# A change to a kernel

A Trainium2 kernel in Tile for eight cores. Each change is traced through the code before it is run; then its result is given, and at the end why.

## The inputs

From the reference program:

~~~python
kernel_name = 'mk_adaln_d1_jaxref_r4_da4f79'
~~~

The reference program's inputs, by name, type and shape, before any split over the cores:

~~~text
L0_attn_x: bfloat16 [4, 512, 512]
L0_attn_W_qkv: bfloat16 [1536, 512]
L0_attn_b_qkv: bfloat16 [1536]
L0_attn_W_out: bfloat16 [512, 512]
L0_attn_b_out: bfloat16 [512]
L0_ffn_Wg: bfloat16 [8, 512, 512]
L0_ffn_Wu: bfloat16 [8, 512, 512]
L0_ffn_Wd: bfloat16 [8, 512, 512]
L0_ffn_Ga: bfloat16 [2, 512, 64]
L0_ffn_Gb: bfloat16 [2, 64, 512]
L0_ffn_Ua: bfloat16 [2, 512, 64]
L0_ffn_Ub: bfloat16 [2, 64, 512]
L0_ffn_Da: bfloat16 [2, 512, 64]
L0_ffn_Db: bfloat16 [2, 64, 512]
L0_ffn_Wr: bfloat16 [512, 8]
L0_ffn_temperature: bfloat16 [1]
L0_c: bfloat16 [4, 512]
L0_wmod: bfloat16 [512, 3072]
~~~

## The kernel

This version passes the check below. Lines that stand in the diff are not repeated here, as marked.

~~~python
import math
import ml_dtypes
import numpy as np
from concourse import bass, mybir
from concourse.libnrt import get_dma_mask_from_physical, logical_to_physical_core_id, PhysicalAddress
F32 = mybir.dt.float32
BF = mybir.dt.bfloat16
F16 = mybir.dt.float16
ALU = mybir.AluOpType
ACT = mybir.ActivationFunctionType
AX = mybir.AxisListType
GROUPS = [list(range(8))]
def input_shard_spec():
    return {
        "L0_attn_x": (("core_a", "core_b"), None, None),
        "L0_c": (("core_a", "core_b"), None),
        "L0_attn_W_qkv": ("hbm", None),
        "L0_attn_b_qkv": ("hbm",),
    }
def _rank_pa(arm, r):
    base = arm.logical - arm.logical % 8
    phys = logical_to_physical_core_id(base + r, arm.node_id_4, trn_type="TRN2")
    return PhysicalAddress.from_phys(phys, node_id=arm.node_id_4)
def kernel(tc, ins, outs):
    nc = tc.nc
    out = outs[0]
    V, S, P, T = nc.vector, nc.scalar, nc.gpsimd, nc.tensor
    x = ins["L0_attn_x"]
    wq = ins["L0_attn_W_qkv"]
    bq = ins["L0_attn_b_qkv"]
    wo = ins["L0_attn_W_out"]
    bo = ins["L0_attn_b_out"]
    wmod = ins["L0_wmod"]
    cin = ins["L0_c"]
    pos = np.arange(512)[None, :]
    fr = 1.0 / 10000.0 ** (np.arange(0, 32, 2, dtype=np.float32) / 32)
    th = (fr.astype(np.float32)[:, None] * pos.astype(np.float32))
    cs, sn = np.cos(th), np.sin(th)
    cos32 = np.concatenate([cs, cs], 0)
    sin32 = np.concatenate([-sn, sn], 0)
    cosf = np.tile(cos32, (4, 1)).astype(np.float32)
    sinf = np.tile(sin32, (4, 1)).astype(np.float32)
    small = np.zeros((128, 16), np.float32)
    small[1, 0] = small[4, 0] = 1.0
    small[:, 1] = -0.5
    cf = np.concatenate([cosf, sinf, np.eye(128, dtype=np.float32), small], 1)
    cb = np.zeros((128, 128 * 5 + 16), np.float32)
    cb[:, 0:128] = np.eye(128)
    cb[:, 128:256] = np.where(np.arange(128)[None, :] > np.arange(128)[:, None], -30000.0, 0.0)
    cb[0::32, 256:384] = 1.0
# ... lines 51 to 61 stand in the diff
        wk_cm = tc.sbuf_pool(name="wk1", bufs=2)
# ... lines 63 to 83 stand in the diff
        nc.scalar.dma_start(out=tmpb[:], in_=ins["L0_ffn_temperature"].rearrange("(a n) -> a n", a=1).broadcast_to([128, 1]))
        wrt = per.tile([128, 4, 8], BF, name="wrt")
        nc.scalar.dma_start(out=wrt[:], in_=ins["L0_ffn_Wr"].rearrange("(k p) e -> p k e", p=128))
        pid = nc.sync.partition_id()
        xo = per.tile([128, 2, 512], BF, name="xo")
        nc.sync.dma_start(out=xo[:], in_=x[0, bass.ds((pid % 2) * 256, 256), :].rearrange("(i p) d -> p i d", p=128))
        ga_n = per.tile([128, 2, 4, 64], BF, name="ga_n")
        ua_n = per.tile([128, 2, 4, 64], BF, name="ua_n")
        da_n = per.tile([128, 2, 4, 64], BF, name="da_n")
        gb_t = per.tile([64, 2, 512], BF, name="gb_t")
        ub_t = per.tile([64, 2, 512], BF, name="ub_t")
        db_t = per.tile([64, 2, 512], BF, name="db_t")
        for t_, n_ in ((ga_n, "Ga"), (ua_n, "Ua"), (da_n, "Da")):
            nc.sync.dma_start(out=t_[:], in_=ins["L0_ffn_" + n_].rearrange("e (k p) r -> p e k r", p=128))
        for t_, n_ in ((gb_t, "Gb"), (ub_t, "Ub"), (db_t, "Db")):
            nc.sync.dma_start(out=t_[:], in_=ins["L0_ffn_" + n_].rearrange("e r f -> r e f"))
        wts = {}
        def load_w(e, pool, eng):
            for n_ in ("Wg", "Wu", "Wd"):
                t_ = pool.tile([128, 4, 512], BF, name=f"{n_}{e}")
                eng.dma_start(out=t_[:], in_=ins["L0_ffn_" + n_][e].rearrange("(k p) f -> p k f", p=128))
                wts[n_, e] = t_[:]
        load_w(0, per, nc.sync)
        load_w(1, per, nc.sync)
        cosf_t, sinf_t = cft[:, 0:512], cft[:, 512:1024]
        idf, sml = cft[:, 1024:1152], cft[:, 1152:1168]
        idb, msk, sel = cbt[:, 0:128], cbt[:, 128:256], cbt[:, 256:384]
        selR, bsel = cbt[0:8, 384:512], cbt[0:1, 512:520]
        ones1 = per.tile([1, 128], BF, name="ones1")
# ... lines 113 to 120 stand in the diff
        gab = per.tile([128, 512], F32, name="gab")
        gbb = per.tile([128, 512], F32, name="gbb")
        ew = per.tile([128, 2, 8], F32, name="ew")
        if True:
            sg = at.tile([128, 4], F32, name="sg")
            S.activation(sg[:], ct[:], ACT.Tanh, scale=0.5)
            V.tensor_scalar(sg[:], sg[:], 0.5, 0.5, op0=ALU.mult, op1=ALU.add)
            sc = at.tile([128, 4], F32, name="sc")
            V.tensor_tensor(sc[:], sg[:], ct[:], op=ALU.mult)
            sc2 = at.tile([128, 4, 2], BF, name="sc2")
# ... lines 131 to 151 stand in the diff
            c8l = at1.tile([128, 4, 8], BF, name="c8l")
            V.memset(c8h[:], 0.0)
            V.memset(c8l[:], 0.0)
            for src, o in ((ca1[:], 0), (modc[:, 0, :], 3)):
                sb_ = src.unsqueeze(2).broadcast_to([128, 4, 3])
                V.tensor_copy(c8h[:, :, o:o + 3], sb_)
                V.tensor_tensor(c8l[:, :, o:o + 3], sb_, c8h[:, :, o:o + 3], op=ALU.subtract)
            st6 = at1.tile([128, 4, 6], F32, name="st6")
            mv = at.tile([128, 4, 2], F32, name="mv")
            for t in range(4):
                V.bn_stats(st6[:, t, :], xt[:, t, :])
                V.bn_aggr(mv[:, t, :], st6[:, t, :])
            ve = at.tile([128, 4], F32, name="ve")
            V.tensor_scalar(ve[:], mv[:, :, 1], 1e-5, None, op0=ALU.add)
            rst = at.tile([128, 4], F32, name="rst")
            P.tensor_tensor(rst[:], ve[:], sml[:, 1:2].broadcast_to([128, 4]), op=ALU.pow)
            std = at.tile([128, 4], F32, name="std")
            V.tensor_tensor(std[:], ve[:], rst[:], op=ALU.mult)
            ngm = at.tile([128, 4], F32, name="ngm")
            V.tensor_scalar(ngm[:], mv[:, :, 0], -1.0, None, op0=ALU.mult)
            f8 = at1.tile([128, 4, 8], BF, name="f8")
            for src, h0, h1, l0 in ((ngm, 0, 1, 2), (std, 3, 4, 5), (rst, 6, 6, 7)):
                V.tensor_copy(f8[:, :, h0], src[:])
                if h1 != h0:
                    V.tensor_copy(f8[:, :, h1], src[:])
                V.tensor_tensor(f8[:, :, l0], src[:], f8[:, :, h0], op=ALU.subtract)
            r8p = psT.tile([8, 512], BF, tag="t", name="r8p")
            for t in range(4):
                T.transpose(r8p[:, t * 128:(t + 1) * 128], f8[:, t, :], idb)
            rows8 = at1.tile([8, 512], BF, name="rows8")
            S.activation(rows8[:], r8p[:], ACT.Copy)
            rp = psA.tile([128, 512], F32, tag="a", name="rp")
            T.matmul(rp[:], selR, rows8[:], start=True, stop=True)
            cosR = at1.tile([128, 512], F32, name="cosR")
            sinR = at1.tile([128, 512], F32, name="sinR")
            V.tensor_tensor(cosR[:], rp[:], cosf_t, op=ALU.mult)
            V.tensor_tensor(sinR[:], rp[:], sinf_t, op=ALU.mult)
            xsh = [at1.tile([128, 512], BF, name=f"xsh{k}") for k in range(4)]
            xsl = [at1.tile([128, 512], BF, name=f"xsl{k}") for k in range(4)]
            for k in range(4):
                xp = psA.tile([128, 512], BF, tag="a", name="xp")
                for t in range(4):
                    T.transpose(xp[:, t * 128:(t + 1) * 128], xt[:, t, k * 128:(k + 1) * 128], idb)
                S.activation(xsh[k][:], xp[:], ACT.Copy, scale=ca1[:, k:k + 1])
                V.scalar_tensor_tensor(xsl[k][:], xp[:], ca1[:, k:k + 1], xsh[k][:], op0=ALU.mult, op1=ALU.subtract)
            wT = [at1.tile([128, 768], BF, name=f"wT{k}") for k in range(4)]
            for k in range(4):
                wp = psA.tile([128, 768], BF, tag="a", name="wp")
                for t in range(6):
                    T.transpose(wp[:, t * 128:(t + 1) * 128], wqn[:, t, k * 128:(k + 1) * 128], idb)
                S.activation(wT[k][:].rearrange("p (t h i) -> p t h i", t=3, h=8), wp[:].rearrange("p (h t i) -> p t h i", t=3, h=8), ACT.Copy)
            bqv = bqr[:].rearrange("p (h t i) -> p t h i", t=3, h=8)
            rowsC = at1.tile([8, 768], BF, name="rowsC")
            lv = sml[0:8, 0:1]
            lv2 = at.tile([8, 1], F32, name="lv2")
            V.tensor_scalar(lv2[:], lv, -2.0, 1.0, op0=ALU.mult, op1=ALU.add)
            for c0, c1 in ((0, 512), (512, 768)):
                up = psT.tile([8, 512], F32, tag="t", name="up")
                u_ = up[:, 0:c1 - c0]
                for k in range(4):
                    T.matmul(u_, c8h[:, k, :], wT[k][:, c0:c1], start=(k == 0), stop=False)
                    T.matmul(u_, c8l[:, k, :], wT[k][:, c0:c1], start=False, stop=False)
                T.matmul(u_, bsel, bqv[:, c0 // 256:c1 // 256], start=False, stop=True)
                uh = wk.tile([8, 512], BF, name="uh")
                S.activation(uh[:, 0:c1 - c0], u_, ACT.Copy)
                ut = wk.tile([8, 512], F32, name="ut")
                V.tensor_scalar(ut[:, 0:c1 - c0], uh[:, 0:c1 - c0], lv2[:], None, op0=ALU.mult)
# ... lines 219 to 226 stand in the diff
                for k in range(4):
                    T.matmul(pp[:], wT[k][:, hs], xsh[k][:], start=(k == 0), stop=False)
                    T.matmul(pp[:], wT[k][:, hs], xsl[k][:], start=False, stop=False)
                T.matmul(pp[:], rowsC[:, hs], rows8[:], start=False, stop=True)
                sh = wk.tile([128, 512], F32, tag="f2k", bufs=6, name="sh")
                V.stream_shuffle(sh[:], pp[:], swap)
                t1 = wk.tile([128, 512], F32, tag="f2k", bufs=6, name="t1")
                V.tensor_tensor(t1[:], pp[:], cosR[:], op=ALU.mult)
                t2 = wk.tile([128, 512], F32, tag="f2k", bufs=6, name="t2")
# ... lines 236 to 245 stand in the diff
                for k in range(4):
                    T.matmul(pp[:], xsh[k][:, ts], wT[k][:, 512:768], start=(k == 0), stop=False)
                    T.matmul(pp[:], xsl[k][:, ts], wT[k][:, 512:768], start=False, stop=False)
                T.matmul(pp[:], rows8[:, ts], rowsC[:, 512:768], start=False, stop=True)
# ... lines 250 to 340 stand in the diff
                V.tensor_scalar(sgn[:], modc[:, s_, :], 0.0, 2.0, op0=ALU.is_ge, op1=ALU.mult)
                V.tensor_scalar(sgn[:], sgn[:], -1.0, None, op0=ALU.add)
                ab = at.tile([128, 4], F32, name=f"ab{i_}")
                V.tensor_scalar(ab[:], modc[:, s_, :], -1.0, None, op0=ALU.mult)
                V.tensor_tensor(ab[:], ab[:], modc[:, s_, :], op=ALU.max)
                V.tensor_scalar(ab[:], ab[:], 0.25, None, op0=ALU.max)
                V.tensor_tensor(gcl[:, i_, :], ab[:], sgn[:], op=ALU.mult)
            onesf = at.tile([128, 128], F32, name="onesf")
            V.memset(onesf[:], 1.0)
            for i_, dst in ((0, gab), (1, gbb)):
                gp = psA.tile([128, 512], F32, tag="a", name="gp")
                for k in range(4):
                    dg = wk.tile([128, 128], F32, name="dg")
                    V.tensor_scalar(dg[:], idf, gcl[:, i_, k:k + 1], None, op0=ALU.mult)
                    T.matmul(gp[:, k * 128:(k + 1) * 128], onesf[:], dg[:], start=True, stop=True)
                S.activation(dst[:], gp[:], ACT.Copy)
            for k in range(4):
                wp = psA.tile([128, 512], BF, tag="a", name="wop")
# ... lines 359 to 374 stand in the diff
            cb1 = at.tile([128, 4], F32, name="cb1")
            V.tensor_scalar(cb1[:], modc[:, 4, :], 1.0, None, op0=ALU.add)
            for ib in range(2):
# ... lines 378 to 385 stand in the diff
                s6 = wk.tile([128, 6], F32, name="s6")
                V.bn_stats(s6[:], x1[:, ib, :])
                V.bn_aggr(mv2[:, ib, :], s6[:])
                V.tensor_scalar(ve2[:, ib:ib + 1], mv2[:, ib, 1:2], 1e-5, None, op0=ALU.add)
# ... lines 390 to 396 stand in the diff
                for k in range(4):
                    V.tensor_scalar(hf[:, k, :], tp[:, k * 128:(k + 1) * 128], cb1[:, k:k + 1], modc[:, 3, k:k + 1], op0=ALU.mult, op1=ALU.add)
                S.activation(h2h[:, :, isl], hf[:], ACT.Copy)
                V.tensor_tensor(h2l[:, :, isl], hf[:], h2h[:, :, isl], op=ALU.subtract)
            it = at.tile([128, 1], F32, name="it")
            V.tensor_copy(it[:], tmpb[:])
            V.reciprocal(it[:], it[:])
            lp = psT.tile([128, 2, 8], F32, tag="t", name="lp")
            for ib in range(2):
                isl = slice(ib * 128, ib * 128 + 128)
                for k in range(4):
                    T.matmul(lp[:, ib, :], h2h[:, k, isl], wrt[:, k, :], start=(k == 0), stop=False)
                    T.matmul(lp[:, ib, :], h2l[:, k, isl], wrt[:, k, :], start=False, stop=(k == 3))
            lg = at.tile([128, 2, 8], F32, name="lg")
            V.tensor_scalar(lg[:], lp[:], it[:], None, op0=ALU.mult)
            lo = 0.5 - math.log(4.0 / 3.0)
            llo = math.log(lo / (1.0 - lo))
            zn = at.tile([128, 2, 8], F32, name="zn")
            V.tensor_scalar(zn[:], lg[:], 0.0, None, op0=ALU.is_le)
            z2 = at.tile([128, 2, 8], F32, name="z2")
            V.tensor_scalar(z2[:], lg[:], llo, None, op0=ALU.is_ge)
            V.tensor_tensor(zn[:], zn[:], z2[:], op=ALU.mult)
            dd = at.tile([128, 2, 8], F32, name="dd")
            S.activation(dd[:], lg[:], ACT.Tanh, scale=0.5)
            V.tensor_scalar(dd[:], dd[:], 0.5, 0.5 - 1.0 / math.e, op0=ALU.mult, op1=ALU.add)
            S.activation(dd[:], dd[:], ACT.Abs)
            wz = at.tile([128, 2, 8], F32, name="wz")
            S.activation(wz[:], dd[:], ACT.Exp, scale=-10.0)
            V.tensor_tensor(wz[:], wz[:], zn[:], op=ALU.mult)
            fb = at.tile([128, 2, 8], F32, name="fb")
            S.activation(fb[:], dd[:], ACT.Exp, scale=-1.0 / 0.3)
            ws = at.tile([128, 2], F32, name="ws")
            V.reduce_sum(ws[:], wz[:], axis=AX.X)
            nz = at.tile([128, 2], F32, name="nz")
            V.tensor_scalar(nz[:], ws[:], 1e-8, None, op0=ALU.is_lt)
            fr_ = at.tile([128, 2, 8], F32, name="fr_")
            for ib in range(2):
                m8 = wk.tile([128, 8], F32, name="m8")
                V.max(m8[:], fb[:, ib, :])
                V.memset(m8[:, 2:8], -1.0)
                V.match_replace(fr_[:, ib, :], m8[:], fb[:, ib, :], 0.0)
            V.tensor_tensor(fb[:], fb[:], fr_[:], op=ALU.subtract)
            for ib in range(2):
                V.tensor_scalar(fb[:, ib, :], fb[:, ib, :], nz[:, ib:ib + 1], None, op0=ALU.mult)
                V.tensor_scalar(z2[:, ib, :], wz[:, ib, :], nz[:, ib:ib + 1], None, op0=ALU.mult)
            V.tensor_tensor(wz[:], wz[:], z2[:], op=ALU.subtract)
            V.tensor_tensor(wz[:], wz[:], fb[:], op=ALU.add)
            V.reduce_sum(ws[:], wz[:], axis=AX.X)
            V.tensor_scalar(ws[:], ws[:], 1e-8, None, op0=ALU.max)
            V.reciprocal(ws[:], ws[:])
            V.tensor_scalar(ws[:], ws[:], 0.5, None, op0=ALU.mult)
            for ib in range(2):
                V.tensor_scalar(ew[:, ib, :], wz[:, ib, :], ws[:, ib:ib + 1], None, op0=ALU.mult)
            for e in range(2):
                for an, bt, wt in ((ga_n, gb_t, "Wg"), (ua_n, ub_t, "Wu"), (da_n, db_t, "Wd")):
                    for k in range(4):
                        tp = psT.tile([64, 128], BF, tag="t", name="atp")
# ... lines 454 to 466 stand in the diff
                    for w_, p_ in ((wts["Wg", e], gp), (wts["Wu", e], up)):
                        for f in range(2):
# ... lines 469 to 504 stand in the diff
~~~

## The check

Each version is built for the chip and then run in the instruction-level simulator with its race detector on. The run must end, and the outputs must be finite and agree with the reference within bounds. A version can fail by a data race, a semaphore race, a deadlock, NaN or inf, wrong values, a read of memory that it has not written, or a refusal by the build. The simulator fills memory that was never written with NaN and refuses most reads of bytes that still belong to an earlier tile. Tile gives a tile its slot at its first write; tiles of one tag take their slots in the order in which the code first writes them, while other ready work may be reordered; a deadlock over slots is found when the kernel is built.

## Change 1, to the kernel above

~~~diff
--- before.py
+++ after.py
@@ -51,11 +51,14 @@
     cb[6:8, 384:512] = 1.0
     cb[0, 512 + 3:512 + 6] = 1.0
     cb[:, 528:656] = np.where(np.arange(128)[None, :] < np.arange(128)[:, None], -30000.0, 0.0)
+    dch = nc.inline_tensor(np.eye(128, dtype=np.float16), name="ch")
     dcf = nc.inline_tensor(cf, name="cf")
     dcb = nc.inline_tensor(cb.astype(ml_dtypes.bfloat16), name="cb")
-    with tc.sbuf_pool(name="per", bufs=1) as per, tc.psum_pool(name="psA", bufs=3) as psA, tc.psum_pool(name="psS", bufs=3) as psS, \
-            tc.psum_pool(name="psO", bufs=1) as psO, tc.psum_pool(name="psT", bufs=1) as psT:
-        wm = per.tile([128, 4, 6, 512], BF, name="wm")
+    with tc.sbuf_pool(name="per", bufs=1) as per, tc.psum_pool(name="psA", bufs=5) as psA, \
+            tc.psum_pool(name="psO", bufs=1) as psO, tc.psum_pool(name="psT", bufs=2) as psT, \
+            tc.sbuf_pool(name="at2", bufs=1) as at2:
+        wm25 = per.tile([128, 4, 4, 512], BF, name="wm25")
+        psS = psA
         at = per
         at1_cm = tc.sbuf_pool(name="at1", bufs=1)
         at1 = at1_cm.__enter__()
@@ -63,21 +66,25 @@
         wk = wk_cm.__enter__()
         xt = at1.tile([128, 4, 512], BF, name="xt")
         nc.sync.dma_start(out=xt[:], in_=x[0].rearrange("(t p) d -> p t d", p=128))
+        ct = per.tile([128, 4], BF, name="ct")
+        nc.scalar.dma_start(out=ct[:], in_=cin[0].rearrange("(k p) -> p k", p=128))
+        wm01 = at1.tile([128, 4, 2, 512], BF, name="wm01")
+        wmv = wmod.rearrange("(k p) (s c) -> p k s c", p=128, s=6)
+        nc.sync.dma_start(out=wm01[:], in_=wmv[:, :, 0:2, :])
         cbt = per.tile([128, 656], BF, name="cbt")
         nc.scalar.dma_start(out=cbt[:], in_=dcb[:, :])
-        ct = per.tile([128, 4], BF, name="ct")
-        nc.scalar.dma_start(out=ct[:], in_=cin[0].rearrange("(k p) -> p k", p=128))
-        wmv = wmod.rearrange("(k p) (s c) -> p k s c", p=128, s=6)
-        nc.sync.dma_start(out=wm[:, :, 0:2, :], in_=wmv[:, :, 0:2, :])
         wqn = at1.tile([128, 6, 512], BF, name="wqn")
         nc.scalar.dma_start(out=wqn[:], in_=wq.rearrange("(t p) d -> p t d", p=128))
         cft = per.tile([128, 1024 + 128 + 16], F32, name="cft")
         nc.sync.dma_start(out=cft[:], in_=dcf[:, :])
+        idht = per.tile([128, 128], F16, name="idht")
+        nc.scalar.dma_start(out=idht[:], in_=dch[:, :])
+        idh = idht[:]
         bqr = at1.tile([1, 768], BF, name="bqr")
         nc.scalar.dma_start(out=bqr[:], in_=bq.rearrange("(a n) -> a n", a=1))
         won = per.tile([128, 4, 512], BF, name="won")
         nc.sync.dma_start(out=won[:], in_=wo.rearrange("(t p) d -> p t d", p=128))
-        nc.sync.dma_start(out=wm[:, :, 2:6, :], in_=wmv[:, :, 2:6, :])
+        nc.sync.dma_start(out=wm25[:], in_=wmv[:, :, 2:6, :])
         bor = per.tile([1, 512], BF, name="bor")
         nc.scalar.dma_start(out=bor[:], in_=bo.rearrange("(a n) -> a n", a=1))
         tmpb = per.tile([128, 1], BF, name="tmpb")
@@ -113,8 +120,8 @@
         V.memset(ones1[:], 1.0)
         modc = per.tile([128, 6, 4], F32, name="modc")
         woT = [per.tile([128, 512], BF, name=f"woT{k}") for k in range(4)]
-        osend = [per.tile([128, 4, 128], F32, name=f"osend{g}") for g in range(2)]
-        orecv = [per.tile([128, 2, 256], F32, name=f"orecv{g}") for g in range(2)]
+        osend = [per.tile([128, 2, 2, 2, 128], BF, name=f"osend{g}") for g in range(2)]
+        orecv = [per.tile([128, 2, 512], BF, name=f"orecv{g}") for g in range(2)]
         x1 = per.tile([128, 2, 512], F32, name="x1")
         h2h = per.tile([128, 4, 256], BF, name="h2h")
         h2l = per.tile([128, 4, 256], BF, name="h2l")
@@ -131,21 +138,16 @@
             V.tensor_copy(sc2[:, :, 0], sc[:])
             V.tensor_tensor(sc2[:, :, 1], sc[:], sc2[:, :, 0], op=ALU.subtract)
             def mods(lo, hi):
+                wsrc, o_ = (wm01, 0) if lo == 0 else (wm25, 2)
                 mp = psT.tile([128, 6, 4, 2], F32, tag="t", name="mp")
                 for s_ in range(lo, hi):
                     for j in range(4):
                         for k in range(4):
-                            T.matmul(mp[:, s_, j, :], wm[:, k, s_, j * 128:(j + 1) * 128], sc2[:, k, :], start=(k == 0), stop=(k == 3))
+                            T.matmul(mp[:, s_, j, :], wsrc[:, k, s_ - o_, j * 128:(j + 1) * 128], sc2[:, k, :], start=(k == 0), stop=(k == 3))
                 mlo = at.tile([128, 6, 4], F32, name=f"mlo{lo}")
                 S.activation(mlo[:, lo:hi], mp[:, lo:hi, :, 1], ACT.Copy)
                 V.tensor_tensor(modc[:, lo:hi], mp[:, lo:hi, :, 0], mlo[:, lo:hi], op=ALU.add)
             mods(0, 2)
-            mods(2, 6)
-            wmw = wm[:].rearrange("p k s c -> p (k s c)").rearrange("p (e m k f) -> p e m k f", e=2, m=3, k=4)
-            for e in (6, 7):
-                for m_, n_ in enumerate(("Wg", "Wu", "Wd")):
-                    wts[n_, e] = wmw[:, e - 6, m_]
-                    nc.sync.dma_start(out=wts[n_, e], in_=ins["L0_ffn_" + n_][e].rearrange("(k p) f -> p k f", p=128))
             ca1 = at.tile([128, 4], F32, name="ca1")
             V.tensor_scalar(ca1[:], modc[:, 1, :], 1.0, None, op0=ALU.add)
             c8h = at1.tile([128, 4, 8], BF, name="c8h")
@@ -219,8 +221,7 @@
                 V.scalar_tensor_tensor(rowsC[:, c0:c1], u_, lv, ut[:, 0:c1 - c0], op0=ALU.mult, op1=ALU.add)
             swap = [(i + 16) % 32 for i in range(32)]
             qh, ql, kh, kl = {}, {}, {}, {}
-            vt = at1.tile([128, 4, 8, 65], F16, name="vt")
-            V.memset(vt[:, :, :, 64], 1.0)
+            vt = at2.tile([128, 4, 8, 64], F16, name="vt")
             def proj(g, t_, dh, dl):
                 pp = psA.tile([128, 512], F32, tag="a", name="pp")
                 hs = slice(t_ * 256 + g * 128, t_ * 256 + g * 128 + 128)
@@ -236,10 +237,10 @@
                 P.tensor_tensor(t2[:], sh[:], sinR[:], op=ALU.mult)
                 qr = wk.tile([128, 512], F32, tag="f2k", bufs=6, name="qr")
                 P.tensor_tensor(qr[:], t1[:], t2[:], op=ALU.add)
-                dh[g] = at1.tile([128, 512], BF, name=f"h{t_}{g}")
-                dl[g] = at1.tile([128, 512], BF, name=f"l{t_}{g}")
+                dh[g] = at2.tile([128, 512], BF, name=f"h{t_}{g}")
+                dl[g] = at2.tile([128, 512], BF, name=f"l{t_}{g}")
                 S.activation(dh[g][:], qr[:], ACT.Copy)
-                P.tensor_tensor(dl[g][:], qr[:], dh[g][:], op=ALU.subtract)
+                V.tensor_tensor(dl[g][:], qr[:], dh[g][:], op=ALU.subtract)
             def projv(t):
                 pp = psA.tile([128, 256], F32, tag="a", name="pv")
                 ts = slice(t * 128, (t + 1) * 128)
@@ -250,91 +251,103 @@
                 pv = pp[:].rearrange("p (h i) -> p h i", i=32)
                 S.activation(vt[:, t, :, 0:32], pv, ACT.Copy, scale=rst[:, t:t + 1])
                 V.scalar_tensor_tensor(vt[:, t, :, 32:64], pv, rst[:, t:t + 1], vt[:, t, :, 0:32], op0=ALU.mult, op1=ALU.subtract)
-            proj(0, 0, qh, ql)
-            proj(0, 1, kh, kl)
-            for t in range(4):
-                projv(t)
-            proj(1, 0, qh, ql)
-            proj(1, 1, kh, kl)
             isc = 1.0 / math.sqrt(32.0)
-            cm = tc.collective(replica_groups=GROUPS, shared_outs=[orecv[0][:], orecv[1][:]], sems=2)
-            cc = cm.__enter__()
-            for g in range(2):
-                nm = at1.tile([128, 4, 4, 32], BF, name=f"nm{g}")
-                P.memset(nm[:], 0.0)
-                mT = at1.tile([128, 512], BF, name=f"mT{g}")
-                for ib in range(4):
-                    n = (ib + 1) * 128
-                    isl = slice(ib * 128, n)
-                    mx = wk.tile([128, 4], F32, name="mx")
-                    for pr in range(2):
-                        sp = [psA.tile([128, 512], F32, tag="a", name="sp") for _ in range(2)]
-                        for q in range(2):
-                            T.matmul(sp[q][:, isl], idb, msk, start=True, stop=False, skip_group_check=True)
-                        for q in range(2):
-                            r = slice(32 * (2 * pr + q), 32 * (2 * pr + q) + 32)
-                            if ib:
-                                T.matmul(sp[q][:, 0:ib * 128], qh[g][r, isl], kh[g][r, 0:ib * 128], start=False, stop=False, skip_group_check=True)
-                            T.matmul(sp[q][:, isl], qh[g][r, isl], kh[g][r, isl], start=False, stop=True, skip_group_check=True)
-                        for q in range(2):
-                            hh = 2 * pr + q
-                            V.reduce_max(mx[:, hh:hh + 1], sp[q][:, 0:n], axis=AX.X)
-                    V.tensor_scalar(nm[:, ib, :, 0], mx[:], -1.0, None, op0=ALU.mult)
-                    tp = psT.tile([128, 128], BF, tag="t", name="tp")
-                    T.transpose(tp[:], nm[:, ib, :, :].rearrange("p a b -> p (a b)"), idb)
-                    V.tensor_copy(mT[:, isl], tp[:])
-                pts = {}
-                for pr in range(2):
-                    for jb in range(4):
-                        j0 = jb * 128
-                        sps = [psS.tile([128, 512], F32, tag="s", name="st") for _ in range(2)]
-                        ops = []
-                        for q in range(2):
-                            r = slice(32 * (2 * pr + q), 32 * (2 * pr + q) + 32)
-                            ops.append([(kh[g][r, j0:j0 + 128], qh[g][r, j0:512]), (kh[g][r, j0:j0 + 128], ql[g][r, j0:512]),
-                                        (kl[g][r, j0:j0 + 128], qh[g][r, j0:512]), (sel[r, :], mT[r, j0:512])])
-                        for q in range(2):
-                            T.matmul(sps[q][:, j0:j0 + 128], idb, cbt[:, 528:656], start=True, stop=False, skip_group_check=True)
-                        for m in range(4):
-                            for q in range(2):
-                                if jb < 3:
-                                    T.matmul(sps[q][:, j0 + 128:512], ops[q][m][0], ops[q][m][1][:, 128:], start=False, stop=(m == 3), skip_group_check=True)
-                                T.matmul(sps[q][:, j0:j0 + 128], ops[q][m][0], ops[q][m][1][:, 0:128], start=False, stop=(m == 3), skip_group_check=True)
-                        for q in range(2):
-                            hh = 2 * pr + q
-                            pt = wk.tile([128, 512], F16, tag=f"pt{jb}", bufs=4, name="pt")
-                            S.activation(pt[:, j0:512], sps[q][:, j0:512], ACT.Exp, scale=isc)
-                            pts[hh, jb] = pt
-                for ib in range(4):
-                    op = psO.tile([128, 4, 33], F32, tag="o", name="op")
-                    isl = slice(ib * 128, ib * 128 + 128)
-                    for hh in range(4):
-                        h = 4 * g + hh
-                        for jb in range(ib + 1):
-                            T.matmul(op[:, hh, 0:32], pts[hh, jb][:, isl], vt[:, jb, h, 0:32], start=(jb == 0), stop=False, skip_group_check=True)
-                            T.matmul(op[:, hh, 0:33], pts[hh, jb][:, isl], vt[:, jb, h, 32:65], start=False, stop=(jb == ib), skip_group_check=True)
-                    rc = wk.tile([128, 4], F32, name="rc")
-                    V.reciprocal(rc[:], op[:, :, 32])
-                    V.tensor_tensor(osend[g][:, ib, :].rearrange("p (h i) -> p h i", i=32), op[:, :, 0:32], rc[:].unsqueeze(2).broadcast_to([128, 4, 32]), op=ALU.mult)
+            def score(g, ib):
+                n = (ib + 1) * 128
+                isl = slice(ib * 128, n)
+                sp = [psA.tile([128, 512], F32, tag="a", name="sp") for _ in range(4)]
+                for q in range(4):
+                    T.matmul(sp[q][:, isl], idb, msk, start=True, stop=False, skip_group_check=True)
+                for m, (a_, b_) in enumerate(((qh, kh), (qh, kl), (ql, kh))):
+                    for q in range(4):
+                        r = slice(32 * q, 32 * q + 32)
+                        T.matmul(sp[q][:, 0:n], a_[g][r, isl], b_[g][r, 0:n], start=False, stop=(m == 2), skip_group_check=True)
+                mx = at2.tile([128, 4], F32, tag="mx", bufs=3, name="mx")
+                sm = at2.tile([128, 4], F32, tag="sm", bufs=3, name="sm")
+                pn = []
+                for q in range(4):
+                    V.reduce_max(mx[:, q:q + 1], sp[q][:, 0:n], axis=AX.X)
+                    V.tensor_scalar(mx[:, q:q + 1], mx[:, q:q + 1], -isc, None, op0=ALU.mult)
+                pf = []
+                for q in range(4):
+                    pf.append(at2.tile([128, 512], F32, tag="pf", bufs=8, name="pf"))
+                    S.activation(pf[q][:, 0:n], sp[q][:, 0:n], ACT.Exp, bias=mx[:, q:q + 1], scale=isc, accum_out=sm[:, q:q + 1])
+                V.reciprocal(sm[:], sm[:])
+                for q in range(4):
+                    p_ = at2.tile([128, 512], F16, tag="pn", bufs=8, name="pn")
+                    P.tensor_scalar(p_[:, 0:n], pf[q][:, 0:n], sm[:, q:q + 1], None, op0=ALU.mult)
+                    pn.append(p_)
+                return pn
+            def attend(g, ib, pn):
+                nb = ib + 1
+                hp = 8 // nb if nb < 3 else 2
+                hp = min(hp, 4)
+                op = psO.tile([128, 128], F32, tag="o", name="op")
+                pts = []
+                for q0 in range(0, 4, hp):
+                    tp = psT.tile([128, 1024], F16, tag="t", name="ptp")
+                    for q in range(q0, q0 + hp):
+                        for jb in range(nb):
+                            c_ = (q - q0) * nb + jb
+                            T.transpose(tp[:, c_ * 128:(c_ + 1) * 128], pn[q][:, jb * 128:(jb + 1) * 128], idh)
+                    pt = at2.tile([128, 1024], F16, tag="pt", bufs=3, name="pt")
+                    w_ = hp * nb * 128
+                    if (ib + q0 // 2) % 2:
+                        S.activation(pt[:, 0:w_], tp[:, 0:w_], ACT.Copy)
+                    else:
+                        V.tensor_copy(pt[:, 0:w_], tp[:, 0:w_])
+                    pts.append(pt)
+                for jb in range(nb):
+                    for hl in range(2):
+                        for q in range(4):
+                            c_ = (q % hp) * nb + jb
+                            T.matmul(op[32 * q:32 * q + 32, :], vt[:, jb, 4 * g + q, 32 * hl:32 * hl + 32], pts[q // hp][:, c_ * 128:(c_ + 1) * 128],
+                                     start=(jb == 0 and hl == 0), stop=(jb == nb - 1 and hl == 1), skip_group_check=True)
+                S.activation(osend[g][:, ib // 2, 0, ib % 2, :], op[:], ACT.Copy)
+                V.tensor_tensor(osend[g][:, ib // 2, 1, ib % 2, :], op[:], osend[g][:, ib // 2, 0, ib % 2, :], op=ALU.subtract)
+            def exchange(g):
                 for arm in tc.SwitchCoreId([mybir.EngineType.Pool], n=512):
                     par = arm.logical % 2
-                    tot = 0
                     for tgt in (0, 1):
                         pa = _rank_pa(arm, arm.logical % 8 - par + tgt)
                         mask = get_dma_mask_from_physical(arm.pa.phys, pa.phys)
-                        tot += 16
-                        cc.remote_dma(orecv[g][:, par, :], osend[g][:, 2 * tgt:2 * tgt + 2, :].rearrange("p a b -> p (a b)"),
+                        cc.remote_dma(orecv[g][:, par, :], osend[g][:, tgt].rearrange("p a b c -> p (a b c)"),
                                       remote_sem=cc.sems[g], pid=pa.pnc, routing_id=pa.rid, dma_engine_mask=mask)
+            proj(0, 0, qh, ql)
+            proj(0, 1, kh, kl)
+            order = [(g, ib) for g in range(2) for ib in (3, 2, 1, 0)]
+            cm = tc.collective(replica_groups=GROUPS, shared_outs=[orecv[0][:], orecv[1][:]], sems=2)
+            cc = cm.__enter__()
+            prev = None
+            for n_, (g, ib) in enumerate(order):
+                cur = (g, ib, score(g, ib))
+                if n_ == 0:
+                    for t in range(4):
+                        projv(t)
+                    proj(1, 0, qh, ql)
+                    proj(1, 1, kh, kl)
+                    wk_cm.__exit__(None, None, None)
+                    at1_cm.__exit__(None, None, None)
+                    late_cm = tc.sbuf_pool(name="late", bufs=1)
+                    late = late_cm.__enter__()
+                    wk_cm = tc.sbuf_pool(name="wk2", bufs=2)
+                    wk = wk_cm.__enter__()
+                    mods(2, 6)
+                if prev:
+                    attend(*prev)
+                    if prev[1] == 0:
+                        exchange(prev[0])
+                prev = cur
+            attend(*prev)
+            exchange(1)
+            for g in range(2):
                 cc.wait_inc(cc.sems[g], 32, acquire=[orecv[g][:]])
             cm.__exit__(None, None, None)
-            wk_cm.__exit__(None, None, None)
-            at1_cm.__exit__(None, None, None)
-            wk_cm = tc.sbuf_pool(name="wk2", bufs=2)
-            wk = wk_cm.__enter__()
-            late_cm = tc.sbuf_pool(name="late", bufs=1)
-            late = late_cm.__enter__()
-            for e in range(2, 6):
+            wts[("Wg", 6)], wts[("Wu", 6)], wts[("Wd", 6)] = (wm25[:].rearrange("p k s c -> p (k s c)")[:, 2048 * m_:2048 * m_ + 2048].rearrange("p (k f) -> p k f", k=4) for m_ in range(3))
+            for e in (2, 3, 4, 5, 7):
                 load_w(e, late, nc.sync)
+            for n_ in ("Wg", "Wu", "Wd"):
+                nc.sync.dma_start(out=wts[n_, 6], in_=ins["L0_ffn_" + n_][6].rearrange("(k p) f -> p k f", p=128))
             gcl = at.tile([128, 2, 4], F32, name="gcl")
             for i_, s_ in ((0, 2), (1, 5)):
                 sgn = at.tile([128, 4], F32, name=f"sgn{i_}")
@@ -359,16 +372,6 @@
                 for t in range(4):
                     T.transpose(wp[:, t * 128:(t + 1) * 128], won[:, t, k * 128:(k + 1) * 128], idb)
                 S.activation(woT[k][:], wp[:], ACT.Copy)
-            oth = [at.tile([128, 256], BF, name=f"oth{k}") for k in range(4)]
-            otl = [at.tile([128, 256], BF, name=f"otl{k}") for k in range(4)]
-            for g in range(2):
-                for s_ in range(2):
-                    k = 2 * s_ + g
-                    tp = psS.tile([128, 256], F32, tag="s", name="otp")
-                    for ib in range(2):
-                        T.transpose(tp[:, ib * 128:(ib + 1) * 128], orecv[g][:, s_, ib * 128:(ib + 1) * 128], idf)
-                    S.activation(oth[k][:], tp[:], ACT.Copy)
-                    V.tensor_tensor(otl[k][:], tp[:], oth[k][:], op=ALU.subtract)
             mv2 = at.tile([128, 2, 2], F32, name="mv2")
             ve2 = at.tile([128, 2], F32, name="ve2")
             rs2 = at.tile([128, 2], F32, name="rs2")
@@ -378,8 +381,8 @@
                 isl = slice(ib * 128, ib * 128 + 128)
                 pp = psA.tile([128, 512], F32, tag="a", name="po")
                 for k in range(4):
-                    T.matmul(pp[:], oth[k][:, isl], woT[k][:], start=(k == 0), stop=False)
-                    T.matmul(pp[:], otl[k][:, isl], woT[k][:], start=False, stop=False)
+                    T.matmul(pp[:], orecv[k % 2][:, k // 2, ib * 128:ib * 128 + 128], woT[k][:], start=(k == 0), stop=False)
+                    T.matmul(pp[:], orecv[k % 2][:, k // 2, 256 + ib * 128:256 + ib * 128 + 128], woT[k][:], start=False, stop=False)
                 T.matmul(pp[:], ones1[:], bor[:], start=False, stop=True)
                 V.tensor_tensor(x1[:, ib, :], pp[:], gab[:], op=ALU.mult)
                 V.tensor_tensor(x1[:, ib, :], x1[:, ib, :], xo[:, ib, :], op=ALU.add)
@@ -390,7 +393,7 @@
                 P.tensor_tensor(rs2[:, ib:ib + 1], ve2[:, ib:ib + 1], sml[:, 1:2], op=ALU.pow)
                 ln = wk.tile([128, 512], F32, name="ln")
                 V.tensor_scalar(ln[:], x1[:, ib, :], mv2[:, ib, 0:1], rs2[:, ib:ib + 1], op0=ALU.subtract, op1=ALU.mult)
-                tp = psS.tile([128, 512], F32, tag="s", name="ltp")
+                tp = psS.tile([128, 512], F32, tag="a", name="ltp")
                 for k in range(4):
                     T.transpose(tp[:, k * 128:(k + 1) * 128], ln[:, k * 128:(k + 1) * 128], idf)
                 hf = wk.tile([128, 4, 128], F32, name="hf")
@@ -454,13 +457,13 @@
                         T.transpose(tp[:], an[:, e, k, :], idb)
                         aT = wk.tile([64, 128], BF, name="aT")
                         V.tensor_copy(aT[:], tp[:])
-                        pp = psS.tile([128, 512], F32, tag="s", name="lr")
+                        pp = psS.tile([128, 512], F32, tag="a", name="lr")
                         T.matmul(pp[:], aT[:], bt[:, e, :], start=True, stop=True)
                         V.tensor_tensor(wts[wt, e][:, k, :], pp[:], wts[wt, e][:, k, :], op=ALU.add)
         acc = per.tile([128, 2, 512], F32, name="acc")
-        with tc.sbuf_pool(name="fw", bufs=2) as fw:
-            for e in (0, 6, 7, 1, 2, 3, 4, 5):
-                mid = fw.tile([128, 4, 256], BF, name="mid")
+        if True:
+            for e in (0, 1, 2, 3, 4, 5, 7, 6):
+                mid = at2.tile([128, 4, 256], BF, tag="pt", bufs=3, name="mid")
                 for f2 in range(2):
                     gp = psA.tile([128, 2, 256], F32, tag="a", name="g")
                     up = psA.tile([128, 2, 256], F32, tag="a", name="u")
@@ -469,36 +472,34 @@
                             ft = 2 * f2 + f
                             for k in range(4):
                                 T.matmul(p_[:, f, :], w_[:, k, ft * 128:(ft + 1) * 128], h2h[:, k, :], start=(k == 0), stop=(k == 3))
-                    th_ = fw.tile([128, 2, 256], F32, name="th_")
+                    th_ = at2.tile([128, 2, 256], F32, tag="pf", bufs=8, name="th_")
                     S.activation(th_[:], gp[:], ACT.Tanh, scale=0.5)
                     V.scalar_tensor_tensor(th_[:], th_[:], 1.0, gp[:], op0=ALU.add, op1=ALU.mult)
                     V.tensor_tensor(mid[:, 2 * f2:2 * f2 + 2, :], th_[:], up[:], op=ALU.mult)
                 for ib in range(2):
-                    dp = psS.tile([128, 512], F32, tag="s", name="d")
+                    dp = psS.tile([128, 512], F32, tag="a", name="d")
                     for k in range(4):
                         T.matmul(dp[:], mid[:, k, ib * 128:(ib + 1) * 128], wts["Wd", e][:, k, :], start=(k == 0), stop=(k == 3))
                     if e == 0:
                         V.tensor_scalar(acc[:, ib, :], dp[:], ew[:, ib, e:e + 1], None, op0=ALU.mult)
                     else:
                         V.scalar_tensor_tensor(acc[:, ib, :], dp[:], ew[:, ib, e:e + 1], acc[:, ib, :], op0=ALU.mult, op1=ALU.add)
-        big = late.tile([128, 8, 1024], BF, name="big")
-        P.memset(big[:], 0.0)
+        big = nc.dram_tensor("big", [8, 256, 512], BF)
         y = per.tile([128, 1024], BF, name="y")
         for ib in range(2):
             V.tensor_tensor(acc[:, ib, :], acc[:, ib, :], gbb[:], op=ALU.mult)
             V.tensor_tensor(y[:, ib * 512:(ib + 1) * 512], acc[:, ib, :], x1[:, ib, :], op=ALU.add)
-        with tc.collective(replica_groups=GROUPS, shared_outs=[big[:]], sems=1, stream="out") as cc:
+        with tc.collective(replica_groups=GROUPS, shared_outs=[big[:, :, :]], sems=1, stream="out") as cc:
             for arm in tc.SwitchCoreId([mybir.EngineType.Pool], n=512):
                 r = arm.logical % 8
                 pa = _rank_pa(arm, 0)
                 mask = get_dma_mask_from_physical(arm.pa.phys, pa.phys)
-                cc.remote_dma(big[:, r, :], y[:], remote_sem=cc.sems[0], pid=pa.pnc, routing_id=pa.rid, dma_engine_mask=mask)
+                cc.remote_dma(big[r, :, :].rearrange("(i p) d -> p i d", p=128), y[:].rearrange("p (i d) -> p i d", i=2), remote_sem=cc.sems[0], pid=pa.pnc, routing_id=pa.rid, dma_engine_mask=mask)
                 if r == 0:
                     tot = 0
                     for s_ in range(8):
                         tot += bin(get_dma_mask_from_physical(_rank_pa(arm, s_).phys, pa.phys)).count("1")
-                    cc.wait_inc(cc.sems[0], tot, acquire=[big[:]])
-        ov = out.rearrange("b s d -> (b s) d").rearrange("(r i p) d -> p r i d", p=128, i=2)
-        nc.sync.dma_start(out=ov, in_=big[:].rearrange("p r (i d) -> p r i d", i=2))
+                    cc.wait_inc(cc.sems[0], tot, acquire=[big[:, :, :]])
+        nc.sync.dma_start(out=out.rearrange("b s d -> (b s d)").rearrange("(a n) -> a n", a=16), in_=big[:, :, :].rearrange("r t d -> (r t d)").rearrange("(a n) -> a n", a=16))
+        wk_cm.__exit__(None, None, None)
         late_cm.__exit__(None, None, None)
-        wk_cm.__exit__(None, None, None)
~~~

### Trace

1. Hunks in diff order.
 - Constants: DRAM inline `ch`, F16 identity.
 - Pools: psA 3 to 5 bufs, psS aliased to psA, psO 1, psT 2, new `at2`; `wm` split into `wm25` (per) and `wm01` (at1).
 - Loads reordered; `idht` added.
 - `osend` becomes [128,2,2,2,128] BF and `orecv` [128,2,512] BF.
 - `mods` picks its source; `mods(2, 6)` and the loads of experts 6 and 7 move.
 - `vt` loses its ones column; q/k tiles move to at2; `dl` moves to V.
 - Attention is rewritten as `score`, `attend`, `exchange`; pools are swapped inside the collective.
 - Experts 2, 3, 4, 5, 7 go to `late`, expert 6 to `wm25`.
 - `oth`/`otl` removed; `po` reads `orecv`.
 - psS tags become "a"; `mid` and `th_` take at2 tags "pt" and "pf".
 - `big` becomes a DRAM tensor, its memset is removed, and the out DMA is reshaped; the pool exit order is swapped.

2. PSUM space. Banks are 5+1+2 = 8. `ptp` is 1024 F16 = 2048 B, one bank. `wp` is 768 BF = 1536 B. `op` is 512 B. Exactly eight banks; this fits.

3. SBUF, late phase, in bytes.
 - per, large tiles: wm25 16384, cbt 1312, cft 4672, idht 256, won 4096, bor 1024, wrt 64, xo 2048, ga/ua/da 3072, gb/ub/db 6144, six weights 24576, ones1 256, woT 4096, osend 4096, orecv 4096, x1 4096, h2h and h2l 4096, gab and gbb 4096, acc 4096, y 2048. Sum 94624.
 - per, small tiles padded to 32 B, with onesf 512: about 2080. per is 96704.
 - at2: vt 4096, eight q/k tiles 8192, mx and sm 192, pf 16384, pn 8192, pt 6144. Sum 43200.
 - late: 15 x 4096 = 61440. wk2: dg 1024, s6 64, ln 4096, hf 4096, m8 64, aT 512 = 9856.
 - Total 211200 against about 208 KiB. It fits by about 1,600 B.

4. SBUF, early phase. at1: xt 4096, wm01 8192, wqn 6144, bqr 1536, rows8 1024, cosR and sinR 4096, xsh and xsl 8192, wT 6144, rowsC 1536, small tiles about 300, near 41260. wk1: uh 2048, ut 4096, f2k 12288 = 18432. With 139904 the sum is about 199600. It fits.

5. Pool nesting. at2 opens before at1 and wk1. At `n_ == 0` wk exits, then at1, then late and wk2 open; at the end wk exits before late. Is an at1 tile read after the exit? `wT`, `xsh`, `xsl`, `rowsC`, `rows8`, `cosR` are last read in `proj(1, 1, kh, kl)`, just before. `sc2` is in `at = per`; vt, dh and dl are in at2. No late reader remains.

6. Score, first trip (0,3). n=512, isl=384:512. `T.matmul(sp[q][:, isl], idb, msk, start=True...)` clears the whole bank's bits and writes 128 columns. The next matmul covers 0:512 with start=False. By the Trainium skill's PSUM page, columns 0:384 have clear bits and are overwritten, while 384:512 accumulate. Then (qh,kl) and (ql,kh) add. For ib=0, n=128 and all columns add onto the mask. Each q has its own bank, so different row tiles do not share one. The mask direction, j>i on query partitions, is right.

7. Softmax. mx is turned into -isc*max, and `bias=mx[:, q:q + 1], scale=isc` gives exp(isc(s-max)), with the row sum in sm >= 1. `V.reciprocal(sm[:], sm[:])` follows all four columns. The Pool multiply has only SBUF operands. No infinity arises.

8. Slots. psA: score holds 4 of 5, and each is freed by its own Exp, which waits for pf. pf: 8 slots, freed by Pool once pn exists. pn: score 2 needs score 0's four, and `attend(*prev)` for score 0 is written before score 2. Could this cycle? Scores 0 and 1 fill eight, then attend 0 frees four: no cycle. pt: at most 2 of 3 per attend. Experts use gp, up and dp, all within 5.

9. Attend. For nb=4, hp=2: c_ is 0..7 and width 1024. nb=3: hp=2, width 768. nb=2: hp=4, width 1024. nb=1: hp=4, width 512. Index `q // hp` matches the number of pts. Source `pn[q][:, jb*128...]` lies below n. Transposes are F16 in and out with even 128-element runs, so each element lands at its own address.

10. The op accumulation. Four heads write quadrants 32q of one bank, each with start at jb=0, hl=0. Does q=1's start wipe q=0's partial sum? The Trainium skill's PSUM page limits the zero region to the quadrants written, and allows different column tiles in one bank. It closes. The next jb adds in each quadrant. vt slices 0:32 and 32:64 are both written by `projv`, and all four projv calls come before the first attend.

11. Exchange layout. op partition 32q+d is the feature and the column is the token. osend index is [ib//2, hi/lo, ib%2, token]. The receiver has hi at 0:256 and lo at 256:512, so `orecv[k % 2][:, k // 2, 256 + ib * 128...]` reads lo. The feature block is k=2*par+g; it matches. Bytes per partition stay 1024 and each semaphore still receives two transfers, so the wait of 32 is unchanged. Both waits come before `cm.__exit__`; each group has its own semaphore.

12. Experts. `wts[("Wg", 6)]` spans elements 0..6143 of wm25's 8192. The DMAs into it come after the reads by `mods(2, 6)`, on a tracked tile. All eight experts have weights before the loop. modc[2:6] is first used in gcl, after `mods(2, 6)`. The low-rank update still touches only e=0 and 1.

13. Final gather. Core 0 receives `big[r, :, :]` viewed p,i,d from y viewed p,i,d: row i*128+p, correct. out is 2^20 elements, 16 rows of 65536, the same order as r,t,d. On core 0 all eight blocks are written before its wait passes. Does the out DMA wait for it? `acquire=[big[:, :, :]]` names the bytes that DMA reads; whether a raw DRAM tensor is ordered like a tile rests on the builder, which the lines do not show.

14. What did the removed `P.memset(big[:], 0.0)` protect? Every arm targets `_rank_pa(arm, 0)`, so on cores 1 to 7 nobody writes `big`, yet the out DMA runs there and copies unwritten DRAM. Previously those cores emitted zeros, which cannot match real values, so the compared result must be core 0's alone. The copy does no arithmetic and its bytes reach no other core. It fails only if the check inspects the other cores' outputs or a DMA's source for NaN. This stays a real but unproven exposure.

15. Weighing. Arithmetic, PSUM bits, slots, counts and both space sums close. The riskiest new access is the out DMA's read of `big`: on core 0 it is closed by `cc.wait_inc(cc.sems[0], tot, acquire=[big[:, :, :]])`, and on cores 1 to 7 it is unwritten but copied only to outputs the earlier zeros already made meaningless. If that were policed, the failure would be a read of unwritten memory or NaN. A pass is the more likely forecast.

Verdict before the run: it passes the check (chance of passing: 66 in 100).

### Result

The version produced NaN or inf.

~~~text
concourse.bass_interp.WorkerFailure: Worker process crashed during simulation: 2 (exit code 1), 3 (exit code 1), 4 (exit code 1), 5 (exit code 1), 6 (exit code 1), 7 (exit code 1), 8 (exit code 1)
Worker 2 raised bass_rust.NonfiniteError: big has 1048576 nan elements, 100%
(The other workers' errors are in this exception's `raised`, and on stderr.)
~~~

## Trying a fix

Step 14 found it: workers 2 to 8 fit cores 1 to 7, where nothing fills `big`, and 1048576 is 8 x 256 x 512, the whole tensor. The DRAM replacement dropped `P.memset(big[:], 0.0)`; zeros must be stored into `big` before the collective opens.

~~~diff
--- before.py
+++ after.py
@@ -462,4 +462,9 @@
                         V.tensor_tensor(wts[wt, e][:, k, :], pp[:], wts[wt, e][:, k, :], op=ALU.add)
         acc = per.tile([128, 2, 512], F32, name="acc")
+        big = nc.dram_tensor("big", [8, 256, 512], BF)
+        y = per.tile([128, 1024], BF, name="y")
+        V.memset(y[:], 0.0)
+        for r_ in range(8):
+            nc.sync.dma_start(out=big[r_, :, :].rearrange("(i p) d -> p i d", p=128), in_=y[:].rearrange("p (i d) -> p i d", i=2))
         if True:
             for e in (0, 1, 2, 3, 4, 5, 7, 6):
@@ -485,6 +490,4 @@
                     else:
                         V.scalar_tensor_tensor(acc[:, ib, :], dp[:], ew[:, ib, e:e + 1], acc[:, ib, :], op0=ALU.mult, op1=ALU.add)
-        big = nc.dram_tensor("big", [8, 256, 512], BF)
-        y = per.tile([128, 1024], BF, name="y")
         for ib in range(2):
             V.tensor_tensor(acc[:, ib, :], acc[:, ib, :], gbb[:], op=ALU.mult)
~~~

Eight stores of a zeroed `y` cover all 1048576 elements on every core, and `y` is overwritten only after they have read it, so no SBUF is added. The risk is order on the raw DRAM tensor: the stores must finish before `shared_outs` lets peers write core 0's `big`, and before the out DMA reads it. Core 0's values, which the message does not judge, could also hide a second fault. A pass is likelier. Chance of passing: 78 in 100.

The patched version passed the check.

The pass confirms that filling `big` cures the fault and that its raw DRAM stores order well enough for the check; nothing was run on a chip. "must be stored into `big` before the collective opens" is too strict: cores 1 to 7 need defined, finite values only before the out DMA, while core 0 needs no zeros, though any it stores must precede the peers' blocks. Given up are the clear-free gather and `y`'s freedom from the stores. No other printed buffer shows the slip.

## Why change 1 failed

The rule, from the section on the check, is that the simulator fills unwritten memory with NaN and a read of memory that the version has not written fails. Before the change `P.memset(big[:], 0.0)` ran on every core outside any branch, so the copy to `out` had defined bytes also where no block arrives.

On a chip only the checker objects: the seven cores would copy leftover bytes to outputs whose passing value is zeros, and no byte of them reaches core 0.

The trace in hindsight. Step 14 found the fault but misjudged it. It wrote that the copy "fails only if the check inspects the other cores' outputs or a DMA's source for NaN", a condition that the message shows to be met, and the forecast treated it as improbable.

The check requires finite outputs and lists a read of unwritten memory as a failure, with no exemption for some cores or for a DMA. The out DMA stands outside any `if r == 0:`, so seven cores meet the fault on every schedule. Step 15 ranked a certain fault below the closed sums. Its remark that the bytes go only to "outputs the earlier zeros already made meaningless" speaks to harm, not to passing.

Step 13 left open whether the out DMA waits for the count. `acquire=[big[:, :, :]]` makes this core's later reads of `big` wait, so that question closes. Step 12 gives `wts[("Wg", 6)]` elements 0 to 6143 of `wm25`, but the slices `2048 * m_` give it only 0 to 2047; the three weights of expert 6 together span 0 to 6143. This has no part in the failure. The patched version clears and stores `y`, which the sum of step 3 already holds, so its about 1,600 spare bytes stay.

To carry over. When a change drops the memset of a gather buffer or moves the buffer to DRAM, list its writers on each core, and treat a DMA's read of its float data outside the receiving core's branch as a certain checker failure on every core where neither a peer nor the core itself has written the bytes that it reads.
